# Reordered per-head schedule on the tensor and vector engines: gate transpose ahead of the next head's convolution, output sum split by segment

A Trainium2 kernel in raw Bass, reviewed for correctness before it was run.

## The reference

~~~python
import numpy as np
import jax
import jax.numpy as jnp
def _softmax(x, axis=-1):
    return jax.nn.softmax(x, axis=axis)
def _gelu(x):
    return jax.nn.gelu(x, approximate=True)
def _silu(x):
    return jax.nn.silu(x)
def _sigmoid(x):
    return jax.nn.sigmoid(x)
def _layernorm(x, axis=-1, eps=1e-05):
    m = jnp.mean(x, axis=axis, keepdims=True)
    v = jnp.var(x, axis=axis, keepdims=True)
    return (x - m) / jnp.sqrt(v + eps)
def _scatter_add(tgt, idx, src, axis=0):
    return tgt.at[idx].add(src)
def _segment_sum(src, seg, n):
    return jax.ops.segment_sum(src, seg, n)
kernel_name = 'mk_adaln_ffn_d1_seqx_r4_d19bf0'
def setup_inputs(seed: int=0):
    np.random.seed(seed)
    _w = jnp.asarray
    def _rec_inputs():
        import jax
        import jax.numpy as jnp
        _rk = jax.random.key(seed)
        x = -0.0003929 + 0.9999 * jax.random.normal(jax.random.fold_in(_rk, 1), (128, 64, 1024), jnp.float32)
        _lenS = 64 - jax.random.randint(jax.random.fold_in(_rk, 7), (128,), 0, max(1, 64 // 4) + 1, jnp.int32)
        _lenS2 = 64 - jax.random.randint(jax.random.fold_in(_rk, 8), (128,), 0, max(1, 64 // 4) + 1, jnp.int32)
        itok_B_8_3872 = jax.random.randint(jax.random.fold_in(_rk, 11), (128,), 8, 3873, jnp.int32)
        return (x, itok_B_8_3872)
    x, itok_B_8_3872 = _rec_inputs()
    def _L0_cond_setup():
        import math
        import jax, jax.numpy as jnp
        import numpy as np
        H, N, B, L = (64, 64, 16, 1024)
        DT_MIN, DT_MAX = (0.001, 0.1)
        def _get_kernel(log_dt, C, log_A_real, A_imag, length):
            Cc = C[..., 0] + 1j * C[..., 1]
            dt = jnp.exp(log_dt)
            A = -jnp.exp(log_A_real) + 1j * A_imag
            dtA = A * dt[:, None]
            P = dtA[:, :, None] * jnp.arange(length, dtype=jnp.float32)
            Cs = Cc * (jnp.exp(dtA) - 1.0) / A
            K = 2.0 * jnp.einsum('hn,hnl->hl', Cs, jnp.exp(P)).real
            return K
        key = jax.random.key(seed)
        ks = jax.random.split(key, 6)
        u = jax.random.normal(ks[0], (B, H, L), dtype=jnp.float32)
        length = jax.random.randint(ks[1], (B,), 0, L)
        log_dt = jax.random.uniform(ks[2], (H,), dtype=jnp.float32) * (math.log(DT_MAX) - math.log(DT_MIN)) + math.log(DT_MIN)
        C = jax.random.normal(ks[3], (H, N, 2), dtype=jnp.float32)
        log_A_real = jnp.log(0.5 * jnp.ones((H, N), dtype=jnp.float32))
        A_imag = math.pi * jnp.broadcast_to(jnp.arange(N, dtype=jnp.float32), (H, N))
        D = jax.random.normal(ks[4], (H,), dtype=jnp.float32)
        return {'u': u, 'length': length, 'log_dt': log_dt, 'C': C, 'log_A_real': log_A_real, 'A_imag': A_imag, 'D': D}
    _L0_cond_all = _L0_cond_setup()
    _L0_cond_in = {k: v for k, v in _L0_cond_all.items() if k in ('log_dt', 'C', 'log_A_real', 'A_imag', 'D')}
    del _L0_cond_all
    def _L0_ffn_setup():
        import jax, jax.numpy as jnp
        import numpy as np
        NUM_EXPERTS = 8
        TOP_K = 2
        RANK = 16
        LORA_ALPHA = 32
        SCALING = LORA_ALPHA / RANK
        key = jax.random.key(seed)
        ks = jax.random.split(key, 6)
        B, S, D_IN, D_OUT = (4, 512, 1024, 1024)
        x = jax.random.normal(ks[0], (B, S, D_IN), dtype=jnp.float32)
        W_base = jax.random.normal(ks[1], (D_OUT, D_IN), dtype=jnp.float32) * 0.02
        b_base = jax.random.normal(ks[2], (D_OUT,), dtype=jnp.float32) * 0.02
        W_router = jax.random.normal(ks[3], (NUM_EXPERTS, D_IN), dtype=jnp.float32) * 0.02
        A = jax.random.normal(ks[4], (NUM_EXPERTS, RANK, D_IN), dtype=jnp.float32) * 0.02
        Bm = jax.random.normal(ks[5], (D_OUT, RANK), dtype=jnp.float32) * 0.02
        Bm = jnp.broadcast_to(Bm, (NUM_EXPERTS, D_OUT, RANK)) * jnp.arange(1, NUM_EXPERTS + 1, dtype=jnp.float32)[:, None, None] * 0.2
        return {'x': x, 'W_base': W_base, 'b_base': b_base, 'W_router': W_router, 'A': A, 'B': Bm}
    _L0_ffn_all = _L0_ffn_setup()
    _L0_ffn_in = {k: v for k, v in _L0_ffn_all.items() if k in ('W_base', 'b_base', 'W_router', 'A', 'B')}
    del _L0_ffn_all
    return {'x': x, 'itok_B_8_3872': itok_B_8_3872, 'L0_cond_log_dt': _L0_cond_in['log_dt'], 'L0_cond_C': _L0_cond_in['C'], 'L0_cond_log_A_real': _L0_cond_in['log_A_real'], 'L0_cond_A_imag': _L0_cond_in['A_imag'], 'L0_cond_D': _L0_cond_in['D'], 'L0_ffn_W_base': _L0_ffn_in['W_base'], 'L0_ffn_b_base': _L0_ffn_in['b_base'], 'L0_ffn_W_router': _L0_ffn_in['W_router'], 'L0_ffn_A': _L0_ffn_in['A'], 'L0_ffn_B': _L0_ffn_in['B']}
def reference(x, itok_B_8_3872, L0_cond_log_dt, L0_cond_C, L0_cond_log_A_real, L0_cond_A_imag, L0_cond_D, L0_ffn_W_base, L0_ffn_b_base, L0_ffn_W_router, L0_ffn_A, L0_ffn_B):
    import jax
    import jax.numpy as jnp
    def _L0_cond_ref(u, length, log_dt, C, log_A_real, A_imag, D):
        import math
        import jax, jax.numpy as jnp
        import numpy as np
        H, N, B, L = (64, 64, 16, 1024)
        DT_MIN, DT_MAX = (0.001, 0.1)
        def _get_kernel(log_dt, C, log_A_real, A_imag, length):
            Cc = C[..., 0] + 1j * C[..., 1]
            dt = jnp.exp(log_dt)
            A = -jnp.exp(log_A_real) + 1j * A_imag
            dtA = A * dt[:, None]
            P = dtA[:, :, None] * jnp.arange(length, dtype=jnp.float32)
            Cs = Cc * (jnp.exp(dtA) - 1.0) / A
            K = 2.0 * jnp.einsum('hn,hnl->hl', Cs, jnp.exp(P)).real
            return K
        Bq, Hq, Lq = u.shape
        mask = (jnp.arange(Lq) < length[:, None]).astype(u.dtype)
        u_m = u * mask[:, None, :]
        kernel = _get_kernel(log_dt, C, log_A_real, A_imag, Lq)
        n = 2 * Lq
        k_f = jnp.fft.rfft(kernel, n=n)
        u_f = jnp.fft.rfft(u_m, n=n)
        y = jnp.fft.irfft(u_f * k_f, n=n)[..., :Lq]
        y = y + u_m * D[:, None]
        return y * mask[:, None, :]
    def _L0_ffn_ref(x, W_base, b_base, W_router, A, B):
        import jax, jax.numpy as jnp
        import numpy as np
        NUM_EXPERTS = 8
        TOP_K = 2
        RANK = 16
        LORA_ALPHA = 32
        SCALING = LORA_ALPHA / RANK
        bs, seq, d_in = x.shape
        T = bs * seq
        xf = x.reshape(T, d_in)
        base = xf @ W_base.T + b_base
        logits = xf @ W_router.T
        rw, sel = jax.lax.top_k(logits, TOP_K)
        rw = jax.nn.softmax(rw, axis=-1)
        onehot = jax.nn.one_hot(sel, NUM_EXPERTS, dtype=rw.dtype)
        w = jnp.einsum('tk,tke->te', rw, onehot)
        h = jnp.einsum('td,erd->ter', xf, A)
        lora = jnp.einsum('ter,te,eor->to', h, w, B) * SCALING
        return (base + lora).reshape(bs, seq, -1)
    x = x + _L0_ffn_ref(_L0_cond_ref(x, itok_B_8_3872, L0_cond_log_dt, L0_cond_C, L0_cond_log_A_real, L0_cond_A_imag, L0_cond_D), L0_ffn_W_base, L0_ffn_b_base, L0_ffn_W_router, L0_ffn_A, L0_ffn_B)
    return x
_drawn_inputs = setup_inputs
def setup_inputs(seed=0):
    import zlib
    import numpy as np
    out = dict(_drawn_inputs(seed))
    spreads = {'L0_cond_log_A_real': (-0.6931471824645996, 0.2)}
    factors = {'L0_ffn_b_base': 4.058}
    for name, (base, spread) in spreads.items():
        noise = np.random.default_rng([zlib.crc32(name.encode()), seed]).standard_normal(out[name].shape)
        drawn = base * np.exp(spread * noise) if base else spread * noise
        out[name] = jnp.asarray(drawn.astype(out[name].dtype))
    for name, factor in factors.items():
        out[name] = (out[name] * factor).astype(out[name].dtype)
    return out
~~~

## The kernel before

This version passed the check below.

Parts that the change does not touch are left out, as marked.

~~~python
from contextlib import ExitStack
import math
import numpy as np
import concourse.bass as bass
from concourse import mybir
F32 = mybir.dt.float32
F32R = mybir.dt.float32r
I32 = mybir.dt.int32
AX_X = mybir.AxisListType.X
ALU = mybir.AluOpType
ACT = mybir.ActivationFunctionType
P = 128
BANK = 512
MAGIC = 1.5 * 2.0 ** 23
LOG2E = 1.0 / math.log(2.0)
LN2_HI = 0.693359375
LN2_LO = math.log(2.0) - LN2_HI
TWO_PI_1 = 6.28125
TWO_PI_2 = math.floor((2 * math.pi - TWO_PI_1) * 2.0 ** 20) / 2.0 ** 20
TWO_PI_3 = 2 * math.pi - TWO_PI_1 - TWO_PI_2
PI_BELOW = 3.1415925
def s4d_lora_ffn(nc, x, lengths, log_dt, C, log_A_real, A_imag, D, W_base, b_base, W_router, A_lora, B_lora, out):
    B, H, L = x.shape
    N = A_imag.shape[1]
    E, R, _ = A_lora.shape
    O = W_base.shape[0]
    ER = E * R
    NC = L // P
    HALF = NC // 2
    HC = HALF * P
    assert B == P and ER == P and 2 * N == P and HC == BANK and O == L and H % 4 == 0
    SCALING = 32.0 / R
    COLS = O + ER + E
    SEG = [0, 388, 776, COLS]
    LSEG = [0, 388, 776, O]
    A0, R0 = O - SEG[2], O + ER - SEG[2]
    HP = H // 2
    NV = NC - 1
    UNROLL = 4
    GP = UNROLL // 2
    NPOS = P + 1
    LAM_RE, FCOL, LAM_IM = P, NPOS, 2 * NPOS
    TROW = 2 * NPOS + 2
    KROW = 2 * P
    ROUTE_STEPS, GEN_STEPS, TAB_STEPS, KSUM_STEPS = 9, 6, 6, 2
    STATE_STEPS = 2 * (NV - 1)
    ANGLE_STEPS, K_STEPS = 9, 4
    ANGLES_AT = ((), (0, 1), (2,), (3,), (4,), (5,), (6, 7))
    K_AT = ((), (), (), (0,), (1,), (2,), (3,))
    tab_dram = nc.dram_tensor("tab_dram", [H, P, TROW], F32, kind="Internal")
    k_dram = nc.dram_tensor("k_dram", [H, 2, KROW], F32, kind="Internal")
    with ExitStack() as ctx:
        def sb(name, shape, dt=F32):
            return ctx.enter_context(nc.sbuf_tensor(name, shape, dt))
        def sem(name):
            return ctx.enter_context(nc.semaphore(name))
# ... lines 57 to 127 left out
        def bank(name):
            return ctx.enter_context(nc.psum_tensor(name, [P, BANK], F32))
# ... lines 130 to 201 left out
        NB = O // P
# ... lines 203 to 205 left out
        B_UNIT = len(units)
        NUNITS = B_UNIT + 3
        b_slot = len(blocks) % 4
        unit_bank = [ps_base[0], ps_base[1], ps_base[2], ps_y[1]]
        POOL_UNITS = 8
# ... lines 211 to 250 left out
        def toeplitz_source(h):
            return bass.AP(k_dram, h * (2 * KROW) + 1, [[1, P], [KROW, 2], [1, P]])
        def i_left(i, ahead):
            return not isinstance(i, int) or i + ahead < H
        def over_pairs(q):
            return cur[:, q, :].unsqueeze(2).broadcast_to([P, GP, NPOS])
        def tables(engine, g, first=False):
            done = [0]
            def then(ins):
                done[0] += 1
                ins.then_inc(tab_chain, 1)
                engine.wait_ge(tab_chain, TAB_STEPS * g + done[0])
            if not first:
                engine.wait_ge(tab_stored, 64 * g)
                engine.wait_ge(k_summed, g)
# ... lines 266 to 281 left out
        def low_states(engine, i, half):
            a, b = (0, HALF - 1) if half == 0 else (HALF - 1, NV)
            engine.wait_ge(s_hi_ready, 2 * i + half + 1)
            engine.tensor_tensor(s_lo[:, a:b, :], state[:, a:b, :], s_hi[:, a:b, :].bitcast(F32),
                                 ALU.subtract).then_inc(s_lo_ready, 1)
        def low_y(engine, i, half):
            engine.wait_ge(y_hi_ready, 2 * i + half + 1)
            c = slice(half * HALF, (half + 1) * HALF)
            engine.tensor_tensor(y_lo[:, c, :], ym[:, c, :], y_hi[:, c, :].bitcast(F32),
                                 ALU.subtract).then_inc(y_lo_ready[half], 1)
        def low_f(engine, i, j):
            engine.wait_ge(gf_hi_ready, 2 * i + 2)
            engine.tensor_tensor(f_lo[:, j % 2, :], tab[:, j % UNROLL, FCOL + 1:FCOL + NPOS],
                                 f_hi[:, j % 2, :].bitcast(F32), ALU.subtract).then_inc(f_lo_ready, 1)
        xm_reversed = bass.AP(xm, P - 1, [[L, P], [P, NC], [-1, P]])
        chunked = "p (c n) -> p c n"
        block = ctx.enter_context(nc.Block())
        @block.sync
        def _(sp):
            def load_tab(h, j):
                sp.dma_start(tab[:, j, 0:TROW - 1], tab_source(h)).then_inc(tab_loaded[j], 16)
            def load_toep(h, j):
                sp.dma_start(toep[:, j, :, :].bitcast(F32), toeplitz_source(h)).then_inc(toep_loaded[j], 16)
            def store_tables(g):
                sp.wait_ge(comb_ready, g + 1)
# ... lines 307 to 323 left out
            for i in range(4):
                sp.dma_start(stage[:, i, :], blocks[i][0]).then_inc(stage_in[i], 16)
            sp.dma_start(x_slot[:, 0, :], x[:, 0, :]).then_inc(x_loaded[0], 16)
            with nc.allow_non_contiguous_dma(reason="64 values, once"):
                sp.dma_start(d_rows[:], D.rearrange("(g two) -> two g", two=2)).then_inc(d_in, 16)
# ... lines 329 to 331 left out
            def next_block(i):
                sp.wait_ge(wt_turned, 2 * (i - 4) + 2)
                if i < len(blocks):
                    sp.dma_start(stage[:, i % 4, :], blocks[i][0]).then_inc(stage_in[i % 4], 16)
                else:
                    for e in range(E):
                        dst = stage[:, b_slot, :].rearrange("p (c e r) -> p c e r", c=NB, e=E)[:, :, e, :]
# ... lines 339 to 341 left out
            for i in range(5, 8):
                next_block(i)
            sp.dma_start(x_slot[:, 1, :], x[:, 1, :]).then_inc(x_loaded[1], 16)
            for i in range(8, len(blocks) + 1):
                next_block(i)
            sp.wait_ge(pool_low, POOL_UNITS)
            for h in range(2, UNROLL):
                sp.dma_start(x_slot[:, h, :], x[:, h, :]).then_inc(x_loaded[h], 16)
            store_tables(0)
            store_k(0)
# ... lines 352 to 358 left out
            def head(i, j, g=None, last=False):
                if j == 1 and not last:
                    store_tables(g)
                    sp.wait_ge(tab_stored, 64 * g + 64)
                if not last or j + 3 < UNROLL:
                    load_tab(i + 3, (j + 3) % UNROLL)
                if j == 2 and not last:
                    store_k(g)
                    sp.wait_ge(k_stored, 32 * g + 32)
                if not last or j + 2 < UNROLL:
                    load_toep(i + 2, (j + 2) % UNROLL)
                last_head = last and j == UNROLL - 1
                for s in range(3):
                    sp.wait_ge(out_ready[s], i + 1)
                    if last_head:
                        a, b = LSEG[s], LSEG[s + 1]
                        sp.dma_start(out[:, i, a:b], x_slot[:, j, a:b]).then_inc(stored[j], 16)
                if not last_head:
                    sp.dma_start(out[:, i, :], x_slot[:, j, :]).then_inc(stored[j], 16)
            with sp.Fori(0, H // UNROLL - 1) as t:
                for j in range(UNROLL):
                    i = UNROLL * t + j
                    head(i, j, t + 1)
                    sp.wait_ge(stored[j], 16 * t + 16)
                    sp.dma_start(x_slot[:, j, :], x[:, i + UNROLL, :]).then_inc(x_loaded[j], 16)
            for j in range(UNROLL):
                head(H - UNROLL + j, j, last=True)
            for j in range(UNROLL):
                sp.wait_ge(stored[j], 16 * (H // UNROLL) + (32 if j == UNROLL - 1 else 0))
        @block.gpsimd
        def _(pool):
# ... lines 390 to 413 left out
            pool.memset(zeros, 0.0).then_inc(zeros_ready, 1)
            iota(chunk_pos[:], [[P, NC]], channel=1)
            link(iota(mask_rows[:], [[1, L]]))
            pool.wait_ge(lens_in, 32)
            pool.tensor_copy(len_colf[:], len_col[:])
            link(pool.tensor_copy(len_rowf[:], len_row[:]))
            link(pool.tensor_scalar(mask_rows[:], mask_rows[:], len_colf[:, 0:1], None, ALU.is_lt))
            def mask_x(i, j, loads):
                pool.wait_ge(x_loaded[j], loads)
                pool.tensor_tensor(xm_reversed, x_slot[:, j, :].rearrange(chunked, c=NC),
                                   mask_rows[:].rearrange(chunked, c=NC), ALU.mult).then_inc(x_masked, 1)
            def add_bias(i, j):
                pool.wait_ge(x_masked, i + 1)
                pool.tensor_tensor(x_slot[:, j, :], x_slot[:, j, :], bias_rows[:], ALU.add).then_inc(x_biased, 1)
            def decay_argument(g):
                pool.wait_ge(cur_ready, g + 1)
# ... lines 430 to 440 left out
            add_bias(0, 0)
            for c in range(NC):
                ins = pool.tensor_scalar(mask_cols[:, c, :], len_rowf[:], chunk_pos[:, c:c + 1], None, ALU.is_gt)
                ins.then_inc(masks_ready, 1)
# ... lines 445 to 450 left out
            low_f(pool, 1, 1)
            low_y(pool, 0, 1)
            def head(i, j, t=None):
                if i_left(i, 2):
                    low_f(pool, i + 2, j + 2)
                if j == 0 and t is not None:
                    decay_argument(t + 1)
                if i_left(i, 1):
                    low_states(pool, i + 1, 0)
                    low_states(pool, i + 1, 1)
                if i_left(i, 3):
                    pool.wait_ge(u_turned, 2 * i + 6)
                    loads = 16 * (H // UNROLL) if t is None else 16 * t + 16 + 16 * ((j + 3) // UNROLL)
                    mask_x(i + 3, (j + 3) % UNROLL, loads)
                    add_bias(i + 3, (j + 3) % UNROLL)
                if i_left(i, 1):
                    low_y(pool, i + 1, 1)
                if j == 0 and t is not None:
                    tables(pool, t + 1)
            with pool.Fori(0, H // UNROLL - 1) as t:
# ... lines 471 to 475 left out
        def _(act):
# ... lines 477 to 510 left out
            def cross_terms(i, j, c):
                if c == 1:
                    act.wait_ge(v_copied, i + 1)
                else:
                    act.wait_ge(state_chain, STATE_STEPS * i + 2 * (c - 1))
                lam = tab[:, j % UNROLL, LAM_IM:LAM_IM + 1]
                act.activation(cross[0:N, :], state[N:P, c - 1, :], ACT.Copy, scale=lam[N:P])
                act.activation(cross[N:P, :], state[0:N, c - 1, :], ACT.Copy, scale=lam[0:N]).then_inc(cross_ready, 1)
            def split_state(i, half):
                a, b = (0, HALF - 1) if half == 0 else (HALF - 1, NV)
                act.wait_ge(state_chain, STATE_STEPS * i + 2 * (b - 1))
                act.activation(s_hi[:, a:b, :], state[:, a:b, :], ACT.Copy).then_inc(s_hi_ready, 1)
            def states(i, j, half):
                for c in ((1, 2) if half == 0 else range(3, NV)):
                    cross_terms(i, j, c)
                split_state(i, half)
# ... lines 527 to 573 left out
            def head(i, j, t=None):
                if i_left(i, 1):
                    states(i + 1, j + 1, 0)
                    states(i + 1, j + 1, 1)
                act.wait_ge(below_ready, i + 1)
                act.activation(weight[:], below[:], ACT.Exp).then_inc(weight_ready, 1)
                if j == 0 and t is not None:
                    group_decay(t + 1)
                if i_left(i, 2):
                    act.wait_ge(s_lo_ready, 2 * i + 4)
                    copy_v(i + 2)
                if j == 0 and t is not None:
                    preload(ACT.Sin)
                act.wait_ge(hw_turned, i + 1)
                act.activation(hwt_hi[:], ps_h[:, 0:P], ACT.Copy).then_inc(hwt_hi_ready, 1)
                if i_left(i, 1):
                    split_y(i + 1, 0)
                    split_y(i + 1, 1)
                if j == 0 and t is not None:
                    group_sincos(t + 1)
                    preload(ACT.Exp)
                if i_left(i, 3):
                    act.wait_ge(conv_done, 2 * i + 4)
                    split_u(i + 3, j + 3)
                    loads = 16 * (H // UNROLL) if t is None else 16 * t + 16 + 16 * ((j + 3) // UNROLL)
                    act.wait_ge(tab_loaded[(j + 3) % UNROLL], loads)
                    split_gf(i + 3, j + 3)
            with act.Fori(0, H // UNROLL - 1) as t:
# ... lines 602 to 606 left out
        def _(dve):
# ... lines 608 to 623 left out
            EXP_STEPS = 14
            def exp_step(n, v, width, k, r, p, behind):
                if n == 0:
                    ts(r, v, -87.0, 88.0, ALU.max, ALU.min, behind)
                elif n == 1:
                    ts(k, r, LOG2E, MAGIC, ALU.mult, ALU.add, behind)
                elif n == 2:
                    ts(k, k, -MAGIC, None, ALU.add, ALU.bypass, behind)
                elif n == 3:
                    stt(r, k, -LN2_HI, r, ALU.mult, ALU.add, behind)
                elif n == 4:
                    stt(r, k, -LN2_LO, r, ALU.mult, ALU.add, behind)
                elif n == 5:
                    ts(p, r, 1.0 / 5040, None, ALU.mult, ALU.bypass, behind)
                elif n < 12:
                    stt(p, p, 1.0 / math.factorial(12 - n), r, ALU.add, ALU.mult, behind)
                elif n == 12:
                    ts(ki[:, 0:width], k, 127.0, 2.0 ** 23, ALU.add, ALU.mult, behind)
                else:
                    tt(p, p, ki[:, 0:width].bitcast(F32), ALU.mult, behind)
            def magnitude(dst, src):
                return dve.scalar_tensor_tensor(out=dst, in0=src, scalar=-1.0, in1=src, op0=ALU.mult, op1=ALU.max)
            def angle_step(g, n, first=False):
# ... lines 647 to 649 left out
                if n == 0:
                    if not first:
                        dve.wait_ge(comb_ready, g)
                    dve.tensor_copy(cur[:], coef[:, :, bass.ds(GP * g, GP)]).then_inc(cur_ready, 1)
# ... lines 654 to 657 left out
                elif n == 2:
                    dve.tensor_scalar(turns[:], theta[:], 1 / (2 * math.pi), MAGIC, ALU.mult,
                                      ALU.add).then_inc(gen_chain, 1)
                elif n == 3:
                    dve.tensor_scalar(turns[:], turns[:], -MAGIC, None, ALU.add, ALU.bypass).then_inc(gen_chain, 1)
                elif n < 7:
                    part = (TWO_PI_1, TWO_PI_2, TWO_PI_3)[n - 4]
                    dve.scalar_tensor_tensor(out=theta[:], in0=turns[:], scalar=-part, in1=theta[:], op0=ALU.mult,
                                             op1=ALU.add).then_inc(gen_chain, 1)
                elif n == 7:
                    dve.tensor_scalar(theta[:], theta[:], -PI_BELOW, PI_BELOW, ALU.max,
                                      ALU.min).then_inc(angle_ready, 1)
                else:
                    dve.wait_ge(angle_ready, 2 * g + 1)
                    magnitude(turns[:], theta[:]).then_inc(angle_ready, 1)
            def k_step(g, n, sums=k_bank):
# ... lines 674 to 676 left out
                elif n == 1:
                    dve.wait_ge(ksum_chain, KSUM_STEPS * g + 1)
                    dve.tensor_tensor(k_full[:, :, 0], k_full[:, :, 0], d_rows[:, bass.ds(GP * g, GP)],
                                      ALU.add).then_inc(ksum_chain, 1)
                elif n == 2:
                    dve.wait_ge(ksum_chain, KSUM_STEPS * g + 2)
                    dve.tensor_copy(k_split[:, 0, :, :], k_full[:]).then_inc(k_ready, 1)
                else:
                    dve.wait_ge(k_ready, 2 * g + 1)
                    dve.tensor_tensor(k_split[:, 1, :, :], k_full[:], k_split[:, 0, :, :].bitcast(F32),
# ... lines 687 to 701 left out
            def states(i, j, half, g=None, unit=None):
                for c in ((1, 2) if half == 0 else range(3, NV)):
                    at = STATE_STEPS * i + 2 * (c - 1)
                    if c == 1:
                        dve.wait_ge(v_copied, i + 1)
                    else:
                        dve.wait_ge(state_chain, at)
                    dve.scalar_tensor_tensor(out=state[:, c, :], in0=state[:, c - 1, :],
                                             scalar=tab[:, j % UNROLL, LAM_RE:LAM_RE + 1], in1=state[:, c, :],
                                             op0=ALU.mult, op1=ALU.add).then_inc(state_chain, 1)
                    if unit is not None:
                        weight_low(unit + c - 1)
                    if g is not None and j == 1:
                        for n in ANGLES_AT[c]:
                            angle_step(g, n)
                    if g is not None and j == 3:
                        for n in K_AT[c]:
                            k_step(g, n)
                    dve.wait_ge(state_chain, at + 1)
                    dve.wait_ge(cross_ready, (NV - 1) * i + c)
                    dve.tensor_tensor(state[:, c, :], state[:, c, :], cross[:], ALU.add).then_inc(state_chain, 1)
            def mask_y(i, half):
                dve.wait_ge(conv_done, 2 * i + half + 1)
                c = slice(half * HALF, (half + 1) * HALF)
                dve.tensor_tensor(ym[:, c, :], ps_y[half][:].rearrange(chunked, c=HALF),
                                  mask_cols[:, c, :], ALU.mult).then_inc(y_masked, 1)
            def route(i):
                done = [0]
                def then(ins):
                    done[0] += 1
                    ins.then_inc(route_chain, 1)
                    dve.wait_ge(route_chain, ROUTE_STEPS * i + done[0])
                dve.wait_ge(h_done, i + 1)
                dve.tensor_copy(logit[:], ps_base[2][:, R0:R0 + E])
                then(dve.tensor_reduce(top[:], ps_base[2][:, R0:R0 + E], AX_X, ALU.max))
                dve.tensor_scalar(below[:], logit[:], top[:, 0:1], None, ALU.subtract).then_inc(below_ready, 1)
                then(dve.tensor_tensor(before[:], logit[:].unsqueeze(1).broadcast_to([P, E, E]),
                                       logit[:].unsqueeze(2).broadcast_to([P, E, E]), ALU.is_ge))
                then(dve.tensor_tensor(before[:], before[:], lower[:], ALU.mult))
                then(dve.tensor_tensor(balance[:], before[:], before[:].rearrange("p e f -> p f e"), ALU.subtract))
                then(dve.tensor_reduce(rank[:], balance[:], AX_X, ALU.add))
                then(dve.tensor_tensor(gate[:], rank[:], rank_limit[:], ALU.is_lt))
                dve.wait_ge(weight_ready, i + 1)
                then(dve.tensor_tensor(gate[:], gate[:], weight[:], ALU.mult))
                then(dve.tensor_reduce(total[:], gate[:], AX_X, ALU.add))
                then(dve.reciprocal(total[:], total[:]))
                assert done[0] == ROUTE_STEPS
                dve.scalar_tensor_tensor(out=hw[:], in0=ps_base[2][:, A0:A0 + ER].rearrange("p (e r) -> p e r", e=E),
                                         scalar=total[:, 0:1], in1=gate[:].unsqueeze(2).broadcast_to([P, E, R]),
                                         op0=ALU.mult, op1=ALU.mult).then_inc(hw_ready, 1)
            def split_hw(i):
                dve.wait_ge(hwt_hi_ready, i + 1)
                dve.tensor_tensor(hwt_lo[:], ps_h[:, 0:P], hwt_hi[:].bitcast(F32),
                                  ALU.subtract).then_inc(hwt_lo_ready, 1)
            def sum_out(i, j):
                dve.wait_ge(x_biased, i + 1)
                for s_ in range(3):
                    dve.wait_ge(lora_done, 3 * i + s_ + 1)
                    a, b = LSEG[s_], LSEG[s_ + 1]
                    dve.tensor_tensor(x_slot[:, j, a:b], ps_base[s_][:, 0:b - a], x_slot[:, j, a:b],
                                      ALU.add).then_inc(out_ready[s_], 1)
            dve.wait_ge(lin_in, 32)
            s = [v[:, 0:N] for v in small]
            ex = small[6]
            for n in range(EXP_STEPS):
                exp_step(n, lin[:], N + 1, small[0][:], small[1][:], small[7][:], 0)
            tt(ex[:], small[7][:], ki[:].bitcast(F32), ALU.add)
            mag, dt = ex[:, 0:N], ex[:, N:N + 1]
            a_nat, w_nat = nat[:, 0, 0, :], nat[:, 1, 0, :]
            angle, quot, inv, em1 = s[2], s[3], s[9], s[8]
            settle(0)
            dve.wait_ge(aim_c_in, 32)
            ts(angle, aim[:], dt, None, ALU.mult, ALU.bypass, 1)
            ts(a_nat, mag, dt, -1.0, ALU.mult, ALU.mult, 1)
            ts(w_nat, aim[:], dt, None, ALU.mult, ALU.bypass, 1)
            for n in range(EXP_STEPS):
                exp_step(n, a_nat, N, s[0], s[1], s[7], 1 if n < 13 else 0)
                if n == 0:
                    ts(quot, angle, 1 / (2 * math.pi), MAGIC, ALU.mult, ALU.add, 1)
                elif n == 1:
                    ts(quot, quot, -MAGIC, None, ALU.add, ALU.bypass, 1)
                elif n < 5:
                    stt(angle, quot, -(TWO_PI_1, TWO_PI_2, TWO_PI_3)[n - 2], angle, ALU.mult, ALU.add, 1)
                elif n == 5:
                    ts(angle, angle, -PI_BELOW, PI_BELOW, ALU.max, ALU.min, 1)
                elif n == 6:
                    settle(1)
                    magnitude(quot, angle).then_inc(half_angle, 1)
                    dve.wait_ge(half_angle, 1)
                elif n == 7:
                    tt(inv, mag, mag, ALU.mult, 1)
                elif n == 8:
                    tt(em1, aim[:], aim[:], ALU.mult, 1)
                elif n == 9:
                    tt(inv, inv, em1, ALU.add, 0)
                elif n == 10:
                    settle(1)
                    link(dve.reciprocal(inv, inv))
            stt(em1, ki[:, 0:N].bitcast(F32), -1.0, s[7], ALU.add, ALU.add, 0)
            dve.wait_ge(half_sin, 2)
            sn, cs = s[4], s[5]
            c_re, c_im = cc[:, :, 0], cc[:, :, 1]
            tt(s[0], sn, sn, ALU.mult, 1)
            tt(s[2], sn, cs, ALU.mult, 1)
            ts(s[0], s[0], -2.0, None, ALU.mult, ALU.bypass, 1)
            stt(s[2], em1, 1.0, s[2], ALU.add, ALU.mult, 1)
            stt(s[1], s[0], 1.0, em1, ALU.add, ALU.mult, 1)
            ts(s[2], s[2], 2.0, None, ALU.mult, ALU.bypass, 1)
            tt(s[1], s[1], s[0], ALU.add, 1)
            tt(s[4], c_im, s[2], ALU.mult, 1)
            tt(s[3], c_re, s[1], ALU.mult, 1)
            tt(s[7], c_re, s[2], ALU.mult, 1)
            tt(s[5], c_im, s[1], ALU.mult, 1)
            tt(s[3], s[3], s[4], ALU.subtract, 1)
            tt(s[7], s[7], s[5], ALU.add, 1)
            tt(s[2], s[3], mag, ALU.mult, 1)
            tt(s[1], s[7], aim[:], ALU.mult, 1)
            tt(s[4], s[3], aim[:], ALU.mult, 1)
            tt(s[5], s[7], mag, ALU.mult, 1)
            tt(s[1], s[1], s[2], ALU.subtract, 1)
            stt(s[4], s[4], -1.0, s[5], ALU.mult, ALU.subtract, 1)
            stt(nat[:, 2, 0, :], s[1], 2.0, inv, ALU.mult, ALU.mult, 1)
            stt(nat[:, 3, 0, :], s[4], 2.0, inv, ALU.mult, ALU.mult, 1)
            stt(nat[:, 4, 0, :], s[1], -2.0, inv, ALU.mult, ALU.mult, 1)
            settle(0)
            dve.tensor_copy(nat[:, :, 1, :], nat[:, :, 0, :]).then_inc(nat_ready, 1)
            dve.wait_ge(nat_turned, 1)
            turned = ps_h[:, 0:5 * H].rearrange("p (k h two) -> p k h two", k=5, two=2)
            dve.tensor_copy(coef[0:N, :, :], turned[0:N, :, :, 0]).then_inc(coef_ready, 1)
            dve.tensor_copy(coef[N:P, :, :], turned[N:P, :, :, 1]).then_inc(coef_ready, 1)
            dve.wait_ge(coef_ready, 2)
            dve.wait_ge(const_ready, 6)
            for n in range(ANGLE_STEPS):
                angle_step(0, n, first=True)
            for u in range(POOL_UNITS, POOL_UNITS + 3):
                weight_low(u)
            tables(dve, 0, first=True)
            split_u(0, 0)
            split_g(0)
            dve.wait_ge(d_in, 16)
            for n in range(K_STEPS):
                k_step(0, n, ps_y[0][0:2, 0:GP * P])
            for u in range(POOL_UNITS + 3, U_S0):
                weight_low(u)
            states(0, 0, 0, unit=U_S0)
            low_states(dve, 0, 0)
            states(0, 0, 1, unit=U_S0)
            dve.wait_ge(masks_ready, NC)
            mask_y(0, 0)
            split_u(1, 1)
            split_g(1)
            low_y(dve, 0, 0)
            mask_y(0, 1)
            split_u(2, 2)
            split_g(2)
            def head(i, j, t=None):
                g = None if t is None else t + 1
                if i_left(i, 1):
                    states(i + 1, j + 1, 0, g)
                    states(i + 1, j + 1, 1, g)
                if j == 0 and t is not None:
                    angle_step(g, 8)
                route(i)
                if i_left(i, 1):
                    mask_y(i + 1, 0)
                split_hw(i)
                if i_left(i, 1):
                    mask_y(i + 1, 1)
                if i_left(i, 1):
                    low_y(dve, i + 1, 0)
                sum_out(i, j)
                if i_left(i, 3):
                    split_u(i + 3, j + 3)
                    split_g(i + 3)
            with dve.Fori(0, H // UNROLL - 1) as t:
                for j in range(UNROLL):
                    head(UNROLL * t + j, j, t)
            for i in range(H - UNROLL, H):
                head(i, i % UNROLL)
        @block.tensor
        def _(pe):
            def turn_x(i):
                pe.wait_ge(x_masked, i + 1)
                for half in range(2):
                    for k in range(HALF):
                        c = half * HALF + k
                        mm = pe.transpose(ps_u[half][:, k * P:(k + 1) * P], xm[:, c * P:(c + 1) * P], ident[:])
                    mm.then_inc(u_turned, 1)
            def turn_g(i, j, loads):
                pe.wait_ge(tab_loaded[j % UNROLL], loads)
                pe.transpose(ps_h[:, 0:P], tab[:, j % UNROLL, 0:P], ident[:]).then_inc(g_turned, 1)
            def input_product(i, j):
                pe.wait_ge(u_lo_ready, 2 * i + 2)
                pe.wait_ge(g_lo_ready, i + 1)
                for half in range(2):
                    a, b = half * HALF, min((half + 1) * HALF, NV)
                    for n, (g, u) in enumerate(((g_hi, u_hi), (g_hi, u_lo), (g_lo, u_hi))):
                        mm = pe.matmul(ps_u[half][:, 0:(b - a) * P], g[:], u[:, j % 2, a:b, :],
                                       start=(n == 0), stop=(n == 2))
                mm.then_inc(v_done, 1)
            def conv(i, j, half):
                c = slice(half * HALF, (half + 1) * HALF)
                for n, (part, u) in enumerate(((0, u_hi), (0, u_lo), (1, u_hi))):
                    pe.matmul(ps_y[half][:], toep[:, j % UNROLL, part, :], u[:, j % 2, c, :],
                              start=(n == 0), stop=False)
                a, b = (0, HALF - 1) if half == 0 else (HALF - 1, NV)
                if half == 0:
                    pe.wait_ge(f_lo_ready, i + 1)
                pe.wait_ge(s_lo_ready, 2 * i + half + 1)
                for n, (f, s) in enumerate(((f_hi, s_hi), (f_hi, s_lo), (f_lo, s_hi))):
                    mm = pe.matmul(ps_y[half][:, BANK - (b - a) * P:BANK], f[:, j % 2, :], s[:, a:b, :],
                                   start=False, stop=(n == 2))
                mm.then_inc(conv_done, 1)
            def linear(chunks, pieces):
                for s in pieces:
                    for c in chunks:
                        for n, (y, w) in enumerate(((y_hi, w_hi), (y_hi, w_lo), (y_lo, w_hi))):
                            mm = pe.matmul(ps_base[s][:, 0:SEG[s + 1] - SEG[s]], y[:, c, :],
                                           w[:, c, SEG[s]:SEG[s + 1]], start=(c == 0 and n == 0),
                                           stop=(c == NC - 1 and n == 2))
                return mm
            def linear_start(i):
                pe.wait_ge(y_lo_ready[0], i + 1)
                for s in range(3):
                    pe.wait_ge(out_ready[s], i)
                    linear(range(2), [s])
            def turn_hw(i):
                pe.wait_ge(hw_ready, i + 1)
                pe.transpose(ps_h[:, 0:P], hw[:].rearrange("p e r -> p (e r)"), ident[:]).then_inc(hw_turned, 1)
            def lora(i):
                pe.wait_ge(hwt_lo_ready, i + 1)
                for s in range(3):
                    a, b = LSEG[s], LSEG[s + 1]
                    for n, (h, w) in enumerate(((hwt_hi, b2_hi), (hwt_hi, b2_lo), (hwt_lo, b2_hi))):
                        mm = pe.matmul(ps_base[s][:, 0:b - a], h[:], w[:, a:b], start=False, stop=(n == 2),
                                       skip_group_check=True)
                    mm.then_inc(lora_done, 1)
            def sum_k(g, sums=k_bank):
                pe.wait_ge(comb_ready, g + 1)
# ... lines 941 to 947 left out
                mm = pe.transpose(ps_h[:, k * H:(k + 1) * H], nat[:, k, :, :].rearrange("h two n -> h (two n)"),
                                  ident[0:H, 0:H])
            mm.then_inc(nat_turned, 1)
            for u in range(U_NAT, U_X0):
                weight_unit(pe, u)
            turn_x(0)
            pe.wait_ge(const_ready, 6)
            sum_k(0, ps_y[0][0:2, 0:GP * P])
            turn_g(0, 0, 16)
            for u in range(U_X0, U_S0):
                weight_unit(pe, u)
            input_product(0, 0)
            for u in range(U_S0, NUNITS - 2):
                weight_unit(pe, u)
            pe.wait_ge(v_copied, 1)
            turn_x(1)
            turn_g(1, 1, 16)
            for u in range(NUNITS - 2, NUNITS):
                weight_unit(pe, u)
            pe.wait_ge(k_ready, 2)
            pe.wait_ge(toep_loaded[0], 16)
            conv(0, 0, 0)
            pe.wait_ge(pool_low, POOL_UNITS)
            pe.wait_ge(dve_low, NUNITS - POOL_UNITS)
            conv(0, 0, 1)
            input_product(1, 1)
            pe.wait_ge(y_lo_ready[0], 1)
            linear(range(2), [0])
            pe.wait_ge(v_copied, 2)
            turn_x(2)
            turn_g(2, 2, 16)
            linear(range(2), [1, 2])
            def head(i, j, t=None):
                def loads(ahead):
                    return 16 * (H // UNROLL) if t is None else 16 * t + 16 + 16 * ((j + ahead) // UNROLL)
                linear(range(2, HALF), [0])
                if j == 2 and t is not None:
                    pe.wait_ge(g_lo_ready, i + 3)
                    sum_k(t + 1)
                linear(range(2, HALF), [1, 2])
                pe.wait_ge(y_lo_ready[1], i + 1)
                linear(range(HALF, NC), [2]).then_inc(h_done, 1)
                if i_left(i, 2):
                    input_product(i + 2, j + 2)
                linear(range(HALF, NC), [0])
                if i_left(i, 1):
                    linear(range(HALF, NC), [1])
                else:
                    linear(range(HALF, NC - 2), [1])
                    turn_hw(i)
                    linear(range(NC - 2, NC), [1])
                if i_left(i, 1):
                    pe.wait_ge(toep_loaded[(j + 1) % UNROLL], loads(1))
                    conv(i + 1, j + 1, 0)
                if j == 2 and t is not None:
                    pe.wait_ge(k_ready, 2 * t + 3)
                if i_left(i, 1):
                    turn_hw(i)
                    conv(i + 1, j + 1, 1)
                lora(i)
                if i_left(i, 3):
                    pe.wait_ge(v_copied, i + 3)
                    turn_x(i + 3)
                    turn_g(i + 3, j + 3, loads(3))
                if i_left(i, 1):
                    linear_start(i + 1)
            with pe.Fori(0, H // UNROLL - 1) as t:
                for j in range(UNROLL):
                    head(UNROLL * t + j, j, t)
            for i in range(H - UNROLL, H):
                head(i, i % UNROLL)
_INS = ['x', 'itok_B_8_3872', 'L0_cond_log_dt', 'L0_cond_C', 'L0_cond_log_A_real', 'L0_cond_A_imag', 'L0_cond_D',
        'L0_ffn_W_base', 'L0_ffn_b_base', 'L0_ffn_W_router', 'L0_ffn_A', 'L0_ffn_B']
def kernel(**inputs):
    import concourse.bacc as _bacc
    from concourse.bass_utils import run_bass_kernel_spmd as _run
    nc = _bacc.Bacc("TRN2", target_bir_lowering=False, num_devices=1)
    arrays, args = {}, []
    for name in _INS:
        a = np.ascontiguousarray(inputs[name])
        arrays[f"in_{name}_dram"] = a
        args.append(nc.dram_tensor(f"in_{name}_dram", a.shape, mybir.dt.from_np(a.dtype), kind="ExternalInput").ap())
    args.append(nc.dram_tensor("out_0_dram", inputs['x'].shape, F32, kind="ExternalOutput").ap())
    s4d_lora_ffn(nc, *args)
    r = _run(nc, [arrays], core_ids=[0])
    return r.results[0]["out_0_dram"]
~~~

## The change

The change takes the LoRA gate path off the tail of each head. The tensor engine now transposes `hw` right after the base product and runs both halves of the next head's convolution while ScalarE and VectorE split the transposed gate. VectorE does `split_hw` straight after routing. It sums the output one segment at a time, with half 1 of the next head's masking placed between segments 0 and 1, so the tensor engine can restart the first accumulator bank sooner.

~~~diff
--- before.py
+++ after.py
@@ -752,15 +752,15 @@
             def split_hw(i):
                 dve.wait_ge(hwt_hi_ready, i + 1)
                 dve.tensor_tensor(hwt_lo[:], ps_h[:, 0:P], hwt_hi[:].bitcast(F32),
                                   ALU.subtract).then_inc(hwt_lo_ready, 1)
-            def sum_out(i, j):
-                dve.wait_ge(x_biased, i + 1)
-                for s_ in range(3):
-                    dve.wait_ge(lora_done, 3 * i + s_ + 1)
-                    a, b = LSEG[s_], LSEG[s_ + 1]
-                    dve.tensor_tensor(x_slot[:, j, a:b], ps_base[s_][:, 0:b - a], x_slot[:, j, a:b],
-                                      ALU.add).then_inc(out_ready[s_], 1)
+            def sum_out(i, j, s_):
+                if s_ == 0:
+                    dve.wait_ge(x_biased, i + 1)
+                dve.wait_ge(lora_done, 3 * i + s_ + 1)
+                a, b = LSEG[s_], LSEG[s_ + 1]
+                dve.tensor_tensor(x_slot[:, j, a:b], ps_base[s_][:, 0:b - a], x_slot[:, j, a:b],
+                                  ALU.add).then_inc(out_ready[s_], 1)
             dve.wait_ge(lin_in, 32)
             s = [v[:, 0:N] for v in small]
             ex = small[6]
             for n in range(EXP_STEPS):
@@ -861,16 +861,17 @@
                     states(i + 1, j + 1, 1, g)
                 if j == 0 and t is not None:
                     angle_step(g, 8)
                 route(i)
+                split_hw(i)
                 if i_left(i, 1):
                     mask_y(i + 1, 0)
-                split_hw(i)
+                    low_y(dve, i + 1, 0)
+                sum_out(i, j, 0)
                 if i_left(i, 1):
                     mask_y(i + 1, 1)
-                if i_left(i, 1):
-                    low_y(dve, i + 1, 0)
-                sum_out(i, j)
+                sum_out(i, j, 1)
+                sum_out(i, j, 2)
                 if i_left(i, 3):
                     split_u(i + 3, j + 3)
                     split_g(i + 3)
             with dve.Fori(0, H // UNROLL - 1) as t:
@@ -989,21 +990,18 @@
                 linear(range(HALF, NC), [2]).then_inc(h_done, 1)
                 if i_left(i, 2):
                     input_product(i + 2, j + 2)
                 linear(range(HALF, NC), [0])
-                if i_left(i, 1):
-                    linear(range(HALF, NC), [1])
-                else:
-                    linear(range(HALF, NC - 2), [1])
+                linear(range(HALF, NC - 2), [1])
+                if not i_left(i, 1):
                     turn_hw(i)
-                    linear(range(NC - 2, NC), [1])
-                if i_left(i, 1):
-                    pe.wait_ge(toep_loaded[(j + 1) % UNROLL], loads(1))
-                    conv(i + 1, j + 1, 0)
+                linear(range(NC - 2, NC), [1])
                 if j == 2 and t is not None:
                     pe.wait_ge(k_ready, 2 * t + 3)
                 if i_left(i, 1):
                     turn_hw(i)
+                    pe.wait_ge(toep_loaded[(j + 1) % UNROLL], loads(1))
+                    conv(i + 1, j + 1, 0)
                     conv(i + 1, j + 1, 1)
                 lora(i)
                 if i_left(i, 3):
                     pe.wait_ge(v_copied, i + 3)
~~~

## The check

The check is the build for the chip, then a run in the instruction-level simulator with its race detector on. The run must end, and the outputs must be finite and agree with the reference within bounds. The ways it can end:

A. it passes
B. a data race: two accesses to the same memory (SBUF, PSUM or DRAM) that nothing orders, a PSUM bank conflict among them
C. a semaphore race: a wait that different increments can meet, or an increment or clear that is not ordered with a wait and can change what the wait sees
D. deadlock or hang: instructions wait on each other for ever, whether the build finds the cycle, the simulator stops, or the run times out
E. NaN or inf turns up in an output or on the way
F. wrong values: finite, but they differ from the reference by more than the check allows
G. a read of memory that was never written or still holds another tile's data, or an access out of bounds
H. the build refuses the kernel: no space, an operand or instruction that the hardware rules do not allow, or a check of the builder such as low-precision accumulation
I. the chip stops the program with an error

## The review, before the run

The arithmetic is unchanged. Only instruction order on PE and DVE moves, so the risks are a wait cycle and an ordering that the old order gave for free.

**Deadlock.** This is the place that deserves the least trust, because PE now waits on `hw_ready` before `conv(i + 1, j + 1, 0)`.
- `hw_ready` ≥ i+1 needs `route(i)`. That needs `h_done`, raised earlier on PE, and `weight_ready`, which ACT raises before any wait on head i+1's convolution.
- DVE's `states(i + 1, …)` precede `route`. They need `v_copied`, `cross_ready`, at j=0 `comb_ready` from the previous group's `tables` and, at j=2, `sum_k`. None of these needs `conv(i+1)`.
- The chain then runs `turn_hw`, `hwt_hi` on ACT, `split_hw`. In both programs ACT's `hwt_hi` comes before `split_y(i + 1, 0)`, and DVE now has `split_hw` before `mask_y(i + 1, 0)`. The orders agree.
- `low_y(dve, i + 1, 0)` waits `y_hi_ready` ≥ 2i+3. That is ACT's half-0 split, which needs only half 0 masked.
- `sum_out(i, j, 0)` now precedes `mask_y(i + 1, 1)` and waits `lora_done` ≥ 3i+1. `lora(i)` follows `conv(i+1, ·, 1)`, which needs `s_lo_ready` ≥ 2i+4 from Pool, and needs `hwt_lo_ready`, already raised. Neither needs half 1 of `ym`.
- ACT's `split_y(i + 1, 1)`, Pool's `low_y` and, at j=0, sincos and `tables` come later than before. `lora(i)` and `sum_out(i)` wait on none of them.

**PSUM.**
- `ps_h`: `turn_hw(i)` overwrites the transposed G of head i+2. DVE finished `split_g(i+2)` in the previous head, before `route(i)`, so `hw_ready` orders it. `turn_g(i+3)` still follows `lora(i)`, which waited `hwt_lo_ready`.
- `k_bank` is defined in lines not shown. In the old `head`, PE waited `k_ready` only before `turn_hw`, which suggests it shares `ps_h`. The wait `2 * t + 3` still precedes `turn_hw`, and now both convolutions as well.
- `ps_y[0]` and `ps_y[1]`: `conv(i+1)` overwrites what `mask_y(i, ·)` read. PE has already waited `y_lo_ready[0]` in `linear_start(i)` and `y_lo_ready[1]` in head i. Both follow the masking.
- `ps_base`: `linear_start` waits `out_ready[s]` per bank, and `sum_out` still runs s = 0, 1, 2. `out_ready[0]` no longer implies `mask_y(i+1, 1)`, but the next write to `ps_y[1]` sits behind `y_lo_ready[1]` ≥ i+2.

**SBUF.**
- `ym`: `mask_y(i+1, ·)` follows `route(i)`, whose `h_done` lies behind both `y_lo_ready` waits. All readers of head i's `ym` are therefore done.
- `y_hi`/`y_lo` half 0 is last read before `h_done`. Half 1 is rewritten only after `conv_done` ≥ 2i+4, which follows all of `linear` on PE.
- `hwt_hi` is rewritten after `hw_turned` ≥ i+1, later on PE than `lora(i-1)`. `hw` is rewritten after `hwt_hi_ready`.
- `u`, `g_hi`, `f_hi`: ACT still waits `conv_done` ≥ 2i+4 before refilling them.
- `toep`: the `toep_loaded` wait moved with the convolution and still precedes it. The refill of that slot lies behind `out_ready`.
- `x_slot`: the `x_biased` wait is only in the s_=0 call, which comes first on the same queue.

**Counts.** Per head `y_masked` +2, `conv_done` +2, `lora_done` +3 and each `out_ready` +1, as before. Each is raised by one engine in ascending order.

**Accumulation.** With NC=8, segment 1 now takes chunks 4–5 then 6–7. No start flag is set, and stop falls on chunk 7. The order within the bank is the same, so numerics are identical.

**Tail.** For i=63, PE runs chunks 4–5, `turn_hw`, chunks 6–7, then `lora`, as before. DVE runs `route`, `split_hw` and three sums. For i=60–62 `loads(1)` is 256, as before. The only visible caller of `sum_out` is updated.

What remains is waits inside lines not shown, such as the body of `split_y`.

Chances: A 93%, B 2.5%, C 0.5%, D 2.5%, E 0.2%, F 0.7%, G 0.3%, H 0.2%, I 0.1%.

Forecast: A

## The result

The version passed the check.

## Which parts matter

Each of these was run through the same check:

- the change without its part at lines 993 to 1001 (from `if i_left(i, 1):`) of the kernel before: failed with a data race ("PsumBankConflict: PSUM bank conflict (core 0): DVE READ(ps_y0) and the earlier PE WRITE(ps_y0) both use PSUM bank 3, partitions 0-31, and nothing orders them: the earlier instruction is PE instruction #236 and engine DVE is only synchronized with PE instructions through #230. Two engines may not access one 2048-byte PSUM bank within the same 32-partition quadrant at the same time, reads included and whether or not their bytes overlap (here partitions 0-127 on PE and 0-127 on DVE): the bank is one single-ported RAM per partition and the hardware does not ")
- the change without its part at lines 1006 to 1006 (from `conv(i + 1, j + 1, 1)`) of the kernel before: failed with a data race ("RaceCondition: Single-core race (core 0) / READ(toep) without proper synchronization with prior op WRITE(toep) that updates toep_loaded1 to 16, but this READ only waited on toep_loaded1 >= 0. The prior op is SDMA packets on HWDGE queue of SP (qSPDynamicHW) engines 0,1,2,3,4,5,6,7,8,9,10,11,12,13,14,15 (#40 on engine 0). / Prior Instruction I-105 :  SP DMACopy out=[dt.float32@toep_set+256:[[1024, 128], [128, 2], [1, 128]]] in=[dt.float32@k_dram_set+513:[[1, 128], [256, 2], [1, 128]]] queue=qSPDynamicHW mode=Copy oob_is_err=True cce_op=AluOpType.bypass sin")

## Why

The arithmetic is the same in both versions, so the change stands or falls on order. It reorders two engine queues, PE and DVE.

**Next head's convolution behind the gate transpose.** PE now runs `turn_hw(i)`, the wait on `toep_loaded`, `conv(i + 1, j + 1, 0)`, `conv(i + 1, j + 1, 1)` and then `lora(i)`.
- `turn_hw` waits `pe.wait_ge(hw_ready, i + 1)`. DVE raises that at the end of `route(i)`, ahead of `mask_y(i + 1, 0)` on its own queue.
- `route(i)` waits on `h_done`, raised earlier on PE, and on `weight_ready`. No wait shown on that path needs the convolution now behind it, so no cycle forms.

**The duplicated half.** The run that kept old lines 993 to 1001 but also had the new placement issues `conv(i + 1, j + 1, 0)` twice in every head that has a next one.
- The first issue raises `conv_done`, which lets `mask_y` pass `dve.wait_ge(conv_done, 2 * i + half + 1)`.
- Nothing then orders DVE's read of `ps_y[0]` against the writes of the second issue. The tool reported "PsumBankConflict", naming `DVE READ(ps_y0)` and `PE WRITE(ps_y0)`.
- So half 0 must be written once, with one increment, before its reader.

**The missing half.** The run without the part at old line 1006 drops both `conv(i + 1, j + 1, 0)` and its wait on `toep_loaded`.
- `conv(i + 1, j + 1, 1)` then reads `toep` with no `toep_loaded` wait ahead of it. The tool says the read "only waited on toep_loaded1 >= 0".
- The source offset 513 is 1·512 + 1, which is head 1, in slot 1. That slot is first read in `head(0, 0)`.
- In the full change the wait moved with the half-0 convolution and covers half 1 too. The counts would also fall short: `conv_done` would stop at 3 while `mask_y(1, 1)` needs 4. How that would end was not run.

**Output sum in pieces.** `sum_out(i, j, 0)` now stands before `mask_y(i + 1, 1)` and waits on `lora_done`.
- `lora(i)` comes after both convolutions on PE. Those need `toep_loaded`, `s_lo_ready` and `f_lo_ready`, not half 1 of `ym`, so `sum_out` can complete.
- The wait on `x_biased` stays in the first of three calls on one queue.
- Per bank, `linear_start` still waits `pe.wait_ge(out_ready[s], i)`.

**`ps_y` reuse.** `out_ready[0]` no longer implies that half 1 was masked. That does no harm, because the next write to `ps_y[1]` sits behind `pe.wait_ge(y_lo_ready[1], i + 1)` of the following head, and that value comes after the masking.

**`ps_h`.** The wait `pe.wait_ge(k_ready, 2 * t + 3)` still precedes `turn_hw`. If `k_bank` lies in `ps_h`, `turn_hw` must not write that bank before DVE has read the sums, whether or not their bytes overlap. Its wait on `hw_ready` bears on that too, since at j=2 DVE issues the `k_step` calls inside `states(i + 1, j + 1, 1, g)`, ahead of `route(i)`. The placement of `k_bank` and the first `k_step` are in lines left out, and an order with `turn_hw` above the `k_ready` wait was not run.

**Numbers.** Splitting segment 1 into chunks 4–5 and 6–7 keeps the order of accumulation. `stop` still falls at `c == NC - 1`, and no `start` is added.

**Not settled.** Both part runs concern PE, and together they show that removing the old placement and adding the new one must go as a pair. No run shows the DVE reorder alone, or the PE reorder with the old DVE order. By the code neither looks cyclic (not run). The bodies of `split_y`, `split_u` and `split_g` are left out.

## On a chip

The pass gives no time on a chip, so whether the new order shortens a head is open; nothing shown measures it. By the Trainium skill's PSUM page, a bank collision on hardware is not arbitrated and can return wrong data, so the clean order in `ps_y` and `ps_h` must hold there too; the race detector's pass and the waits in the code are what support that.

## The review in hindsight

The forecast was right. The deciding step was tracing the wait on `hw_ready` back through `route(i)`, and then finding that `lora(i)` waits on nothing the delayed `mask_y(i + 1, 1)` supplies. That closes the cycle question for both queues as far as the waits shown go.

The line "the `toep_loaded` wait moved with the convolution and still precedes it" names the order whose loss the second part run reports as a race. The count "`conv_done` +2" per head is what the first part run breaks, with three increments and two writes to `ps_y[0]`.

One argument is thinner than it reads. For the transposed G in `ps_h`, the review lets `hw_ready` order DVE's `split_g(i+2)` and says nothing of ACT's `split_gf`, whose body is left out. Where head i+2 exists, a nearer wait stands on PE itself: `pe.wait_ge(g_lo_ready, i + 1)` inside `input_product(i + 2, …)`, which comes before `turn_hw(i)` in both versions.

## What to carry to other kernels

When a block moves within an engine's queue, check that it leaves the old place and arrives at the new one exactly once, and that its increments per trip still match the waits. In the runs above, a doubled convolution let the reader start on the first increment, with nothing ordering it against the second write. Check also which later instructions relied on a wait inside the moved block: the second half of the convolution had no `toep_loaded` wait of its own.
